# A change to a kernel

A Trainium2 kernel in raw Bass. Each change is traced through the code before it is run; then its result is given, and at the end why.

## The inputs

The reference program's inputs, by name, type and shape:

~~~text
x: float32 [6250, 256]
src: int32 [100000]
dst: int32 [100000]
L0_gnn_W1: float32 [6, 256, 256]
L0_gnn_b1: float32 [6, 256]
L0_gnn_g1: float32 [6, 256]
L0_gnn_be1: float32 [6, 256]
L0_gnn_W2: float32 [6, 256, 256]
L0_gnn_b2: float32 [6, 256]
L0_gnn_g2: float32 [6, 256]
L0_gnn_be2: float32 [6, 256]
L0_mix_kln_weight: float32 [8, 1, 32]
L0_mix_kln_bias: float32 [8, 1, 32]
L0_mix_vln_weight: float32 [8, 1, 32]
L0_mix_vln_bias: float32 [8, 1, 32]
L0_ffn_Wr: float32 [256, 8]
L0_ffn_br: float32 [8]
L0_ffn_W1: float32 [8, 256, 256]
L0_ffn_b1: float32 [8, 256]
L0_ffn_g1: float32 [8, 256]
L0_ffn_be1: float32 [8, 256]
L0_ffn_m1: float32 [8, 256]
L0_ffn_v1: float32 [8, 256]
L0_ffn_W2: float32 [8, 256, 256]
L0_ffn_b2: float32 [8, 256]
L0_ffn_g2: float32 [8, 256]
L0_ffn_be2: float32 [8, 256]
L0_ffn_m2: float32 [8, 256]
L0_ffn_v2: float32 [8, 256]
L0_ffn_Wo: float32 [8, 256, 256]
L0_ffn_bo: float32 [8, 256]
~~~

## The kernel

This version passes the check below. Parts that the changes do not touch are left out, as marked.

~~~python
from contextlib import ExitStack
import numpy as np
import concourse.bass as bass
from concourse import mybir
ALU = mybir.AluOpType
ACT = mybir.ActivationFunctionType
F32 = mybir.dt.float32
F16 = mybir.dt.float16
F8 = mybir.dt.float8e4
I32 = mybir.dt.int32
AX_X = mybir.AxisListType.X
N = 6250
D = 256
E = 100000
P = 128
NT = 49
LASTP = N - 48 * P
L = 6
CH = 480
# ... lines 20 to 27 left out
NDC = 9
STEPS = 196
# ... lines 30 to 35 left out
def plan_slots():
    slots = []
    for t in range(NDC, NCH):
# ... lines 39 to 41 left out
        for s in range(n):
            k0, k1 = max(P * s - P, 0), P * s + P - 1
            lo = max(0, int((k0 - 6.0 * np.sqrt(k0)) / 16) - 2)
            hi = min(w, int((k1 + 6.0 * np.sqrt(k1)) / 16) + 3)
            lo = min(lo, w - 32)
            slots.append((t, s, lo, hi - lo))
    return slots
SLOTS = plan_slots()
NSLOT = len(SLOTS)
# ... lines 51 to 56 stand in the diff
        self.h = nc.alloc_semaphore(name)
        self.n = 0
    def on(self, ins, k=1):
        ins.then_inc(self.h, k)
        self.n += k
        return (self, self.n)
# ... lines 63 to 65 left out
    def on(self, i, ins):
        return self.s[i % len(self.s)].on(ins, 16)
def build(nc, inp, cst, out):
    x, src, dst = inp["x"], inp["src"], inp["dst"]
    pe, dve, act, pool, sp = nc.tensor, nc.vector, nc.scalar, nc.gpsimd, nc.sync
    reached = {}
    def wait(eng, *toks):
        for tok in toks:
            if tok is None:
                continue
            s, v = tok
            key = (id(eng), id(s))
            if reached.get(key, 0) < v:
                eng.wait_ge(s.h, v)
                reached[key] = v
# ... lines 81 to 86 left out
    def at(name, shape, dt, off):
        return nc.alloc_sbuf_tensor_at(name, shape, dt, offset=off)
# ... lines 89 to 91 left out
    R_ZIN = region(2 * 3936)
    R_W = region(2 * 4096)
    PC = at("pieces", [P, NT, 512], F16, R_PC)
# ... lines 95 to 102 stand in the diff
    cf = small("cf", [P, 2 * P + DTILES + 9], F32)
    ident, bmask = cf[:, 0:P], cf[:, P:2 * P]
    wb5 = cf[:, 2 * P:2 * P + DTILES]
    slo = cf[:, 2 * P + DTILES:].rearrange("p (a b) -> p a b", a=3)
    ident8 = small("ident8", [P, P], F8)
    iota = small("iota", [P, 248], F16)
    SK = small("skey", [P, 3 * SROWS], F32)
    SI = small("ssrc", [P, 3 * SROWS], I32)
    ones16 = small("ones16", [P, 1], F16)
    ones32 = small("ones32", [P, P], F32)
    prm = small("prm", [P, 72], F32)
# ... lines 114 to 120 stand in the diff
    flagi = small("flagi", [P, 1], I32)
    wr = small("wr", [P, 2, 8], F32)
    brw = small("brw", [1, 8], F32)
    bo = small("bo_s", [8, D], F32)
    fp = small("fparam", [P, 2, 80], F32)
    fsc = small("fscale", [P, 2, 2, 16], F32)
    fscr = small("fscr", [P, 3, 16], F32)
    fq = fp[:, 0, 0:72].rearrange("p (a b) -> p a b", a=3)
    fio = fp[:, 0, 72:80]
    sc_bn1 = small("scb1", [P, 2, 4], F32)
    scaled = small("scaled", [P, 2, 2], F32)
    id16 = small("id16", [P, P], F16)
    SG_AT = pos["at"]
# ... lines 134 to 145 left out
    bank = [nc.alloc_psum_tensor(f"bank{i}", [P, 512], F32) for i in range(8)]
    psD, psG, psB, psT = bank[0:2], bank[2:4], bank[4:6], bank[6:8]
    def sig(name):
        return Sig(nc, name)
    s_const = sig("s_const")
    s_dve = sig("s_dve")
# ... lines 152 to 155 left out
    s_zin = sig("s_zin")
    s_g = sig("s_g")
    s_gev = sig("s_gev")
    s_act = sig("s_act")
# ... lines 160 to 162 left out
    s_misc = sig("s_misc")
    s_pool = sig("s_pool")
    s_w = Slots(nc, "s_w", 2)
# ... lines 166 to 170 left out
    def V(ins):
        return s_dve.on(ins)
    filler = [None]
    def vlink(tok):
        if filler[0] is not None:
            filler[0]()
        wait(dve, tok)
    def dram(name, shape, dt):
        return nc.dram_tensor(name, shape, dt, kind="Internal").ap()
# ... lines 180 to 208 left out
    t_const = (s_const, s_const.n)
    load_x(2)
    load_x(3)
    t_prm = sig("s_prm").on(sp.dma_start(prm[:, :], inp["gnn_params"]), 16)
    def prmcol(kind, l, h=None):
# ... lines 214 to 226 stand in the diff
        vlink(V(dve.tensor_tensor(a, y, y, ALU.mult)))
        vlink(V(dve.scalar_tensor_tensor(out=b, in0=a, scalar=-0.5, in1=v, op0=ALU.mult, op1=ALU.mult)))
        vlink(V(dve.scalar_tensor_tensor(out=y, in0=b, scalar=1.5, in1=y, op0=ALU.add, op1=ALU.mult)))
        vlink(V(dve.tensor_tensor(a, y, y, ALU.mult)))
        vlink(V(dve.tensor_tensor(b, a, v, ALU.mult)))
        vlink(V(dve.scalar_tensor_tensor(out=a, in0=b, scalar=-10.0 / 3.0, in1=b, op0=ALU.add, op1=ALU.mult)))
        t = V(dve.scalar_tensor_tensor(out=y, in0=a, scalar=5.0, in1=y, op0=ALU.add, op1=ALU.mult))
        vlink(t)
    def rsqrt(y, v, a, b):
        rsqrt_core(y, v, a, b)
        vlink(V(dve.tensor_scalar(y, y, 0.375, None, ALU.mult)))
# ... lines 238 to 243 stand in the diff
    t_m = []
    for j in range(7):
        t_m.append(V(dve.tensor_scalar(M[j][:, :], i5[:, :], F7f[:, j:j + 1], None, ALU.is_gt)))
    wait(pe, t_one)
    tiles = [(P * w, P) for w in range(DTILES)] + [(P * DTILES + SROWS * w, SROWS) for w in range(3)]
    for w, (o, k) in enumerate(tiles):
# ... lines 250 to 252 left out
    t_cnt = s_misc.on(ins)
    cwi = at("cwi", [P, 10], I32, A1 + 17984)
# ... lines 255 to 258 left out
    ps_free = {2: None, 3: None}
    def edge_rows():
        wait(dve, t_cnt, t_const)
# ... lines 262 to 283 left out
    key_tok = {}
    def keys_dve(w):
        g = GE_T[w]
        wait(dve, t_ge[w], t_const)
        hi, lo = kt[0][:, :].bitcast(I32), kt[1][:, :].bitcast(I32)
# ... lines 289 to 292 left out
        vlink(V(dve.scalar_tensor_tensor(out=kt[4][:, :], in0=hi, scalar=float(WD), in1=kt[2][:, :],
                                         op0=ALU.mult, op1=ALU.add)))
        vlink(V(dve.scalar_tensor_tensor(out=kt[5][:, :], in0=kt[2][:, :], scalar=float(WD - 1), in1=kt[3][:, :],
                                         op0=ALU.is_le, op1=ALU.mult)))
        V(dve.scalar_tensor_tensor(out=kt[2][:, :], in0=kt[4][:, :], scalar=1.0, in1=kt[5][:, :],
                                   op0=ALU.add, op1=ALU.mult))
        vlink(V(dve.scalar_tensor_tensor(out=kt[3][:, :], in0=lo, scalar=1.0, in1=kt[5][:, :],
                                         op0=ALU.add, op1=ALU.mult)))
        V(dve.tensor_tensor(kk0[:, 0, :], kt[2][:, 0:P], kt[2][:, P:2 * P], ALU.add))
        key_tok[("kk", w)] = V(dve.tensor_tensor(kk0[:, 1, :], kt[3][:, 0:P], kt[3][:, P:2 * P], ALU.add))
    def G(ins):
        return s_pool.on(ins)
    def glink(tok):
        wait(pool, tok)
    def key_bits(w):
        wait(dve, t_ge[w], key_tok.get(("kk", w - 2)) if w > 2 else None)
# ... lines 309 to 311 left out
    def keys_pool(w):
        hi, lo = phl[w % 2][:, 0, :], phl[w % 2][:, 1, :]
        r, b, c, d = (pkt[j][:, :] for j in range(4))
        wait(pool, key_tok[("bits", w)], t_ge[w], t_const, (s_pool, s_pool.n))
# ... lines 316 to 325 left out
        wait(pool, key_tok.get("tr"))
        G(pool.tensor_tensor(pkk[:, 0, :], b[:, 0:P], b[:, P:2 * P], ALU.add))
        key_tok[("kk", w)] = G(pool.tensor_tensor(pkk[:, 1, :], r[:, 0:P], r[:, P:2 * P], ALU.add))
    def keys_pe(w):
        kk = kk0 if w == 0 else pkk
        wait(pe, key_tok[("kk", w)], t_const, ps_free[2])
# ... lines 332 to 336 left out
        ps_free[2] = s_act.on(act.activation(KL[:, :, P * w:P * w + P],
                                             psG[0][:, 0:256].rearrange("p (a b) -> p a b", a=2), ACT.Copy))
        key_tok[w] = ps_free[2]
    def slot_keys(w):
        g, k = GE_T[DTILES + w], SROWS
        r, b, c, d = (pkt[j][:k, 0:P] for j in range(4))
        wait(pool, t_ge[DTILES + w], t_const, (s_pool, s_pool.n))
# ... lines 344 to 350 left out
        wait(pool, key_tok.get("tr"))
        G(pool.tensor_scalar(pkk[:k, 1, :], g[:k, 256:256 + P], float(N - 1), None, ALU.min))
        key_tok[("kk", "s")] = G(pool.tensor_tensor(pkk[:k, 0, :], r, smask[:k, w, :], ALU.mult))
    def slot_keys_pe(w):
        k, c0 = SROWS, SROWS * w
        wait(pe, key_tok[("kk", "s")], ps_free[3])
        pe.transpose(psG[1][:, 0:k], pkk[:k, 0, :], ident[:k, :k])
        key_tok["tr"] = s_misc.on(pe.transpose(psG[1][:, P:P + k], pkk[:k, 1, :], ident[:k, :k]))
        wait(act, key_tok["tr"])
        s_act.on(act.activation(SK[:, c0:c0 + k], psG[1][:, 0:k], ACT.Copy))
        ps_free[3] = s_act.on(act.activation(SI[:, c0:c0 + k], psG[1][:, P:P + k], ACT.Copy))
# ... lines 362 to 367 left out
    def window_onehot(w):
        wait(dve, key_tok[w // P], bmm_tok.get(w - RING))
# ... lines 370 to 375 left out
    def window_mm(w):
        pr, u = w // 2, w % 2
        ps, fr, r = win_bank(pr)
# ... lines 379 to 385 left out
    def pair_evac(pr, t, l=0):
# ... lines 387 to 389 left out
        ps, fr, r = win_bank(pr)
# ... lines 391 to 393 left out
    def slab_self(t, l=0):
# ... lines 395 to 398 left out
        for a in range(n0 // P, (n1 - 1) // P + 1):
            lo, hi = max(n0, a * P), min(n1, a * P + P)
            o = v[:, a, lo - n0:hi - n0]
            tok = V(dve.tensor_tensor(o, o, ident8[:, lo - a * P:hi - a * P], ALU.add, saturate=False))
        slab_ready[(0, t)] = tok
    def slab_store(t, l=0):
        wait(sp, slab_ready[(0, t)])
        tok = s_store.on(t, sp.dma_start(d_A[t, :, :], SL[slot(l, t)][:, 0:NT * width(t)]))
# ... lines 407 to 418 left out
    xn_stored, lo_tok, xu_tok, hi_tok, ln_tok = {}, {}, {}, {}, {}
    s_hst = sig("s_hst")
    h_stored = {l: [] for l in range(L)}
# ... lines 422 to 431 left out
    def ln_chain(u):
        a0, n, k = UNITS[u]
        y, v, a, b = (lnt[0][:k, 0:n], lnt[1][:k, 0:n], lnt[2][:k, 0:n], lns[u % 2][:k, 1, 0:n])
        wait(dve, xu_tok.get(u - 2))
# ... lines 436 to 440 left out
    def ln_apply(u):
# ... lines 442 to 444 left out
        for i in range(n):
            xu_tok[u] = s_act.on(act.activation(b[:k, i, :], b[:k, i, :], ACT.Identity,
                                                bias=lns[u % 2][:k, 1, i:i + 1], scale=lns[u % 2][:k, 0, i:i + 1]))
# ... lines 448 to 451 left out
    def ln_low(u):
        a0, n, k = UNITS[u]
        wait(dve, hi_tok[u])
        lo_tok[u] = s_lo.on(dve.tensor_tensor(PC[:k, a0:a0 + n, D:2 * D], xg[u % 4][:k, 0:n, :],
                                              PC[:k, a0:a0 + n, 0:D], ALU.subtract))
        wait(sp, lo_tok[u])
# ... lines 458 to 464 left out
    wait(dve, t_const)
# ... lines 466 to 475 left out
        for _ in range(n):
# ... lines 477 to 507 left out
    psD_free = [None, None]
    zin_free = [None, None]
    invq_tok = {}
    dense_tok = {}
    stat_tok = {}
    gemm_done = {}
    def dense_mm(l, t, s, first_wait):
        half, r = s // 98, s % 98
        a, q = r // 2, r % 2
        w = width(t)
        if s == 0:
            wait(pe, slab_ready[(l, t)], t_prm)
        if r == 0:
            wait(pe, psD_free[half])
        wait(pe, first_wait(a))
        k = rows(a)
        v = SL[slot(l, t)][:, 0:NT * w].rearrange("p (a x) -> p a x", a=NT)
        c = D * q + P * half
# ... lines 526 to 605 stand in the diff
                    if s in (10, 16, 22, 28):
                        gemm1_quarter(l, t - 1, (s - 10) // 6)
                if s == 100:
                    zin_evac(l, t, 0)
                dense_mm(l, t, s, first_wait if (t == 0 and s < 98) else lambda a: None)
            slab_free[slot(l, t)] = slab_free[slot(l, t)] + [dense_tok[(l, t, 1)]]
            nl, nt = divmod(NDC * l + t + 2, NDC)
            if nl > 0 and nl < L:
                slab_load(nl, nt)
# ... lines 615 to 620 stand in the diff
    SO = [at(f"so{i}", [P, 96], F16, SG_AT + 1024 * RINGS + 192 * i) for i in range(RINGS)]
    fetched, slot_done, slot_oh = {}, {}, {}
    psS_free = [None, None]
    psS_tok = {}
    def slot_fetch(l, i):
# ... lines 626 to 632 stand in the diff
        fetched[(l, i)] = s_fetch.on(r, pool.indirect_dma_start(
            out=SG[r][:, :], out_offset=None, in_=d_H[:, :],
            in_offset=bass.IndirectOffsetOnAxis(ap=SI[:, i:i + 1], axis=0)))
        wait(dve, free_, key_tok["slots"])
# ... lines 637 to 639 left out
    def psS(l):
        return psT if l == 0 else psB
    def slot_self(l, t):
        w = width(t)
        n0, n1 = CH * t, CH * t + w
        for half in range(2):
            wait(pe, psS_free[half], t_id16)
            if l == 0:
                wait(pe, psT_free[half])
            first = True
            for q in range(2):
                c = D * q + P * half
                for a in range(n0 // P, (n1 - 1) // P + 1):
                    lo, hi = max(n0, a * P), min(n1, a * P + P)
                    k = rows(a)
                    pe.matmul(psS(l)[half][:, lo - n0:hi - n0], PC[:k, a, c:c + P],
                              id16[:k, lo - a * P:hi - a * P], start=first, stop=False, skip_group_check=True)
                    first = False
    def slot_mm(l, i):
        t, s, lo, w = SLOTS[i]
        r = i % RINGS
        wait(pe, fetched[(l, i)], slot_oh[(l, i)])
        for half in range(2):
            for q in range(2):
                c = D * q + P * half
                ins = pe.matmul(psS(l)[half][:, lo:lo + w], SG[r][:, c:c + P], SO[r][:, 0:w], start=False,
                                stop=True, skip_group_check=True)
# ... lines 667 to 677 stand in the diff
    def sparse_side(l, todo, g0, g1):
        add = lambda g, f: todo.setdefault(int(g), []).append(f)
        add(max(0, g0 - 40), lambda: [slot_fetch(l, i) for i in range(LEAD)])
        per = (g1 - g0) / NSLOT
        for i, (t, s, lo, w) in enumerate(SLOTS):
            g = g0 + per * i
# ... lines 684 to 688 left out
            if i + 1 == NSLOT or SLOTS[i + 1][0] != t:
                add(g, lambda t=t, i=i: slot_evac(l, t, i))
                for q in range(4):
# ... lines 692 to 704 stand in the diff
                relu(i + 1)
# ... lines 706 to 713 stand in the diff
        w2_done[l] = g_tok[(l, 1, len(G2) - 1, 1)]
    w2_done = {}
    z_tok = {}
    def z_ready(l, c1):
        return z_tok[(l, [i for i, (c, w) in enumerate(G2) if c + w >= c1][0])]
    r_tok = {}
    bn1_tok = {}
    def h_group(l, j):
        c0, c1 = 512 * j, min(N, 512 * j + 512)
        wait(dve, z_ready(l, c1))
        for m in range(2):
            z = Z[:, m, c0:c1]
            aff_tok[(l, j)] = V(dve.tensor_scalar(z, z, scaled[:, m, 0:1], scaled[:, m, 1:2], ALU.mult, ALU.add))
# ... lines 727 to 739 left out
    def h_pair_out(l, j):
# ... lines 741 to 744 left out
        wait(act, tr_tok[(l, j)], dense_tok.get((l, NCH - 1, 1)))
        th = s_hi.on(act.activation(PC[:k, a:a + n, 0:D], i, ACT.Relu))
        wait(dve, th)
# ... lines 748 to 750 left out
        pc_tok[(l, j)] = psT_free[j % 2]
        if j % 2 == 1 or j == 24:
            a0 = 4 * (j // 2)
            wait(sp, pc_tok[(l, j)], slot_done.get((l, NSLOT - 1)))
# ... lines 755 to 760 left out
    pc_tok = {}
    def h_side(l):
        todo = {}
# ... lines 764 to 775 left out
    def build_side():
        todo = {}
        add = lambda g, f: todo.setdefault(int(g), []).append(f)
# ... lines 779 to 796 left out
    def flag_calc():
# ... lines 798 to 800 left out
        wait(dve, key_tok["mask"])
# ... lines 802 to 808 left out
        wait(pe, (s_dve, s_dve.n), psB_free[1])
# ... lines 810 to 832 left out
        for nm, t_ in (("kln_bias", kbr), ("vln_weight", vwr), ("vln_bias", vbr)):
# ... lines 834 to 853 left out
    def mix_load(g):
        wait(sp, mixb.get(("xcdone", g - 2)))
# ... lines 856 to 858 left out
    def mix_norm(g):
# ... lines 860 to 862 left out
        for i0, n, k in msegs(g):
# ... lines 864 to 872 left out
            wait(act, t, umm.get(g - 1))
# ... lines 874 to 881 left out
        for i0, n, k in msegs(g):
            hs = slice(8 * i0, 8 * i0 + 8 * n)
            V(dve.memset(u[:k, i0:i0 + n, :, P:P + 1], 1.0))
            for h in range(2):
                o = u[:k, i0:i0 + n, h, 0:P].rearrange("p i (h c) -> p i h c", c=32)
                i_ = xc[:k, i0:i0 + n, P * h:P * h + P].rearrange("p i (h c) -> p i h c", c=32)
                s_ = s4[:k, hs].rearrange("p (i h) -> p i h", h=8)[:, :, 4 * h:4 * h + 4]
# ... lines 889 to 931 left out
    def ffn_fold():
        wait(dve, mixb["par"])
        V(dve.tensor_scalar(brw[:, :], brw[:, :], 2048.0, None, ALU.mult))
        for q in range(2):
            b_, g_, be_, m_, v_ = (fp[:, q, 16 * j:16 * j + 16] for j in range(5))
# ... lines 937 to 943 left out
    def mixo_load(g):
        wait(sp, mixb.get(("trdone", g - 2)), mixb.get(("xcdone", 12)), (s_act, s_act.n) if g < 2 else None)
# ... lines 946 to 948 left out
        wait(sp, mstore.get(g - 2), (s_dve, s_dve.n) if g < 2 else None)
# ... lines 950 to 953 left out
    def mixo_a(a):
# ... lines 955 to 963 left out
        wait(act, t, xt_free.get(a - 2))
# ... lines 965 to 984 left out
    def mix_side1():
        todo = {}
        add = lambda g, f: todo.setdefault(g, []).append(f)
# ... lines 988 to 1000 left out
    def mix_side2():
        todo = {}
        add = lambda g, f: todo.setdefault(g, []).append(f)
# ... lines 1004 to 1012 left out
    wb_ = {}
# ... lines 1014 to 1024 left out
    def wload_(j, key):
        mat, e = divmod(j % 24, 8)
        wait(sp, wb_.get(("read", key, j - 4)))
        nm = ("W1", "W2", "Wo")[mat]
        wb_[("ld", key, j)] = s_wload.on(j, sp.dma_start(
            wb_["st"][j % 4][:, :, :], inp[f"L0_ffn_{nm}"][e].rearrange("(k p) n -> p k n", p=P)))
    def wmax(j):
        v = wb_["st"][j % 4][:, :, :].rearrange("p k n -> p (k n)")
        wait(dve, wb_[("ld", "m", j)])
        V(dve.tensor_reduce(wb_["a"][0][:, j:j + 1], v, AX_X, ALU.max))
        wb_[("read", "m", j)] = V(dve.tensor_reduce(wb_["a"][1][:, j:j + 1], v, AX_X, ALU.min))
    def over_partitions(q, n, key):
        def one():
            wait(pe, (s_dve, s_dve.n), psT_free[0])
            wb_[key] = s_misc.on(pe.transpose(psT[0][:n, 0:P], wb_["a"][q][:, 0:n], ident))
        def two():
            c = wb_["c"]
            wait(dve, wb_[key])
            t = V(dve.tensor_reduce(c[:n, 24:25], psT[0][:n, 0:P], AX_X, ALU.max))
            psT_free[0] = t
            vlink(t)
            wb_[key] = V(dve.tensor_scalar(c[:n, 0:n], ident[:n, 0:n], c[:n, 24:25], None, ALU.mult))
        def three():
            c = wb_["c"]
# ... lines 1049 to 1063 stand in the diff
        vlink(V(dve.tensor_scalar(a[1][:, :], a[1][:, :], -1.0, None, ALU.mult)))
        vlink(V(dve.tensor_tensor(a[0][:, :], a[0][:, :], a[1][:, :], ALU.max)))
    def wscale():
# ... lines 1067 to 1073 stand in the diff
        return t.unsqueeze(2).to_broadcast([P, 8, 2])
    def bound(q, rows_):
        a = wb_["a"]
        s_, b_ = fsc[:, q, 0, :], fsc[:, q, 1, :]
        vlink(V(dve.tensor_scalar(a[0][:, 0:16], s_, -1.0, None, ALU.mult)))
        vlink(V(dve.tensor_tensor(a[0][:, 0:16], a[0][:, 0:16], s_, ALU.max)))
        vlink(V(dve.tensor_tensor(pairs(a[0][:, 0:16]), pairs(a[0][:, 0:16]), spread(rows_), ALU.mult)))
        vlink(V(dve.tensor_scalar(a[1][:, 0:16], b_, -1.0, None, ALU.mult)))
        vlink(V(dve.tensor_tensor(a[1][:, 0:16], a[1][:, 0:16], b_, ALU.max)))
        vlink(V(dve.scalar_tensor_tensor(out=a[2][:, 0:16], in0=a[0][:, 0:16], scalar=257.0, in1=a[1][:, 0:16],
                                         op0=ALU.mult, op1=ALU.add)))
    def bound1():
        bound(0, fq[:, 2, 0:8])
    def bound2():
        a = wb_["a"]
# ... lines 1089 to 1095 stand in the diff
        vlink(V(dve.tensor_tensor(s_, s_, spread(a[2][:, 0:8]), ALU.mult)))
        vlink(V(dve.tensor_tensor(b_, b_, spread(a[2][:, 0:8]), ALU.mult)))
        vlink(V(dve.tensor_tensor(fq[:, 1, 8:16], fq[:, 1, 8:16], a[2][:, 8:16], ALU.mult)))
        vlink(V(dve.tensor_tensor(fq[:, 2, 8:16], fq[:, 2, 8:16], fq[:, 2, 0:8], ALU.mult)))
        bound(1, fq[:, 2, 8:16])
    def bound3():
        a = wb_["a"]
# ... lines 1103 to 1109 stand in the diff
        vlink(V(dve.tensor_tensor(b_, b_, spread(a[2][:, 0:8]), ALU.mult)))
        mixb["fold"] = V(dve.tensor_tensor(fio[:, :], fq[:, 1, 16:24], a[2][:, 8:16], ALU.mult))
    def wsplit(j):
        mat, e = divmod(j, 8)
        w_, p_ = wb_["st"][j % 4], wb_["pc"][j % 3]
        q = fq[:, 0, j:j + 1]
        wait(dve, wb_[("ld", "s", j)], wb_.get(("store", j - 3)))
        vlink(V(dve.tensor_scalar(p_[:, :, 0, :], w_[:, :, :], q, None, ALU.mult)))
        t = V(dve.scalar_tensor_tensor(out=p_[:, :, 1, :], in0=w_[:, :, :], scalar=q, in1=p_[:, :, 0, :],
                                       op0=ALU.mult, op1=ALU.subtract))
        wb_[("read", "s", j)] = t
# ... lines 1121 to 1123 left out
    def wprep_side3():
        todo = {}
        add = lambda g, f: todo.setdefault(g, []).append(f)
# ... lines 1127 to 1144 left out
    def wprep_side4():
        todo = {}
        add = lambda g, f: todo.setdefault(g, []).append(f)
# ... lines 1148 to 1154 left out
    def general(l):
# ... lines 1156 to 1167 left out
        acc_banks = [psD[0], psD[1], psB[0], psB[1], psT[0], psT[1]]
        gs = {q: nc.alloc_semaphore(f"s_gen{l}_{q}") for q in "vpgdax"}
        n = {q: 0 for q in gs}
        def on(q, ins, k=1):
            ins.then_inc(gs[q], k)
            n[q] += k
        def w(eng, q, v=None):
            eng.wait_ge(gs[q], n[q] if v is None else v)
        with nc.If(bad != 0):
            nc.all_engine_barrier()
            for tok in mstore.values():
                dve.wait_ge(tok[0].h, tok[1])
# ... lines 1180 to 1183 left out
            fullp = E // GE
            for t_, v_ in ((srcP, src), (dstP, dst)):
                on("d", sp.dma_start(t_[0:fullp, :], v_[0:fullp * GE].rearrange("(p c) -> p c", c=GE)), 16)
# ... lines 1187 to 1192 stand in the diff
            w(dve, "v")
            w(pe, "v")
            for t0 in range(0, NCH, 3):
                ts = list(range(t0, min(t0 + 3, NCH)))
                span = N - CH * t0 if ts[-1] == NCH - 1 else CH * len(ts)
                for j, t in enumerate(ts):
                    wd = width(t)
                    n0, n1 = CH * t, CH * t + wd
                    for half in range(2):
                        ps = acc_banks[2 * j + half]
                        pe.matmul(ps[:, 0:wd], zr[:, 0:P], zr[:, 0:wd], start=True, stop=False,
                                  skip_group_check=True)
                        for q in range(2):
                            c = D * q + P * half
                            for a in range(n0 // P, (n1 - 1) // P + 1):
                                lo, hi = max(n0, a * P), min(n1, a * P + P)
# ... lines 1209 to 1213 left out
                with nc.Fori(0, GE) as e:
# ... lines 1215 to 1229 left out
                    for j, t in enumerate(ts):
                        for half in range(2):
                            for q in range(2):
                                c = D * q + P * half
                                ins = pe.matmul(acc_banks[2 * j + half][:, 0:width(t)], gb[:, c:c + P],
                                                oh[:, CH * j:CH * j + width(t)], start=False, stop=False,
# ... lines 1236 to 1238 left out
                n["v"] += 3 * GE
                n["g"] += 16 * GE
                for j, t in enumerate(ts):
# ... lines 1242 to 1255 stand in the diff
                        on("v", dve.bn_stats(st[0][:, m, t, :], psG[m][:, 0:wd]))
                    w(act, "v")
                    for m in range(2):
                        on("a", act.activation(Z[:, m, CH * t:CH * t + wd], psG[m][:, 0:wd], ACT.Identity,
                                               bias=prmcol("b1", l, m)))
# ... lines 1261 to 1265 left out
    s_fw = sig("s_fw")
# ... lines 1267 to 1306 left out
    def mb_load(c):
        wait(sp, x1t.get(c - 3), *mstore.values())
        for i0, n, k in mems(c):
            mbt[c] = s_mb.on(c, sp.dma_start(fb["m"][c % 3][:k, i0:i0 + n, :], grows(d_M, c, i0, n, k)))
    def ffn_load():
        wait(sp, (s_dense, s_dense.n), *a_stored.values(), *[wb_[("store", j)] for j in (21, 22, 23)])
# ... lines 1313 to 1318 left out
        for _ in range(n):
            yield
    def prep(c):
# ... lines 1322 to 1324 left out
        wait(dve, z_ready(L - 1, c1))
# ... lines 1326 to 1356 left out
        wait(dve, t, ffn_tok.get("xn"))
        t = V(dve.tensor_scalar(v, fb["mv"][:, 0:n_, 1], 1e-5, None, ALU.add))
# ... lines 1359 to 1371 left out
                lambda: dve.scalar_tensor_tensor(out=nb, in0=fb["mv"][:, 0:n_, 0], scalar=-1.0, in1=y,
                                                 op0=ALU.mult, op1=ALU.mult))):
# ... lines 1374 to 1377 left out
        wait(act, t, ffn_tok.get(("xt", c - 2)))
        for i, a in enumerate(g_):
            k = rows(a)
            t = s_act.on(act.activation(fb["xn"][c % 2][:k, i, :], X1[:k, a, :], ACT.Identity,
                                        bias=fb["ln"][:k, i, 4:5], scale=fb["ln"][:k, i, 1:2]))
# ... lines 1383 to 1395 left out
        for h in range(2):
            wait(act, tt[h], ffn_tok.get(("p1", c - 2)))
# ... lines 1398 to 1431 left out
        t = each(lambda i, k, n: s_act.on(act.activation(r1[:k, i, :], r0[:k, i, :], ACT.Exp,
                                                         scale=1.0 / 2048.0)))
# ... lines 1434 to 1454 left out
        wait(act, t, ffn_tok.get("bo"))
# ... lines 1456 to 1479 left out
    def hidden(h, f, ps, q, e, m, n):
        b_, s_ = (fsc[:, q, j, 2 * e + m:2 * e + m + 1] for j in (1, 0))
        th = s_act.on(act.activation(h[:, m, 0, 0:n], ps[m][:, 0:n], ACT.Relu, bias=b_, scale=s_))
        tf = s_act.on(act.activation(f[m][:, 0:n], ps[m][:, 0:n], ACT.Relu, bias=b_, scale=s_))
        wait(dve, tf)
# ... lines 1485 to 1487 left out
    def expert1(c, e):
# ... lines 1489 to 1491 left out
        for m in range(2):
            wait(pe, hf1.get(m))
# ... lines 1494 to 1498 left out
            wait(act, t, mixb["fold"], ffn_tok.get("p2"))
# ... lines 1500 to 1502 left out
    def expert2(c, e):
# ... lines 1504 to 1506 left out
        for m in range(2):
            wait(pe, hf2.get(m))
            for j, (k, px, pw) in enumerate(PASSES):
                wait(pe, hs1[k][2 if px else 0])
# ... lines 1511 to 1514 left out
            wait(act, t, ffn_tok.get("p3"))
# ... lines 1516 to 1518 left out
    def expert3(c, e):
        a0 = group(c)[0]
        wait(pe, fb["fwwo"])
        for pr, (i0, nn, kr) in enumerate(subs(c)):
            wait(pe, psB_free[pr])
            for u in range(nn):
                i = i0 + u
                for j, (k, px, pw) in enumerate(PASSES):
                    wait(pe, hs2[k][2 if px else 0])
# ... lines 1528 to 1546 left out
    kbr, vwr, vbr = (at(f"mixrow{i}", [P, D], F32, R_KEEP + 1024 * i) for i in range(3))
# ... lines 1548 to 1551 left out
    bad = None
    for l in range(L):
# ... lines 1554 to 1570 stand in the diff
            bad = nc.values_load(flagi[0:1, 0:1], min_val=0, max_val=1)
        general(l)
        if l == L - 1:
            tail_setup()
            ffn_load()
            for c in range(3):
                mb_load(c)
# ... lines 1578 to 1593 stand in the diff
        next(steps[0], None)
    first = prep(0)
# ... lines 1596 to 1625 left out
    for i, (t, s, lo, w) in enumerate(SLOTS):
# ... lines 1627 to 1652 left out
def kernel(**inputs):
# ... lines 1654 to 1661 left out
    inp = {k: declare(k, v) for k, v in pack(inputs).items()}
# ... lines 1663 to 1667 left out
~~~

## The check

Each version is built for the chip and then run in the instruction-level simulator with its race detector on. The run must end, and the outputs must be finite and agree with the reference within bounds. A version can fail by a data race, a semaphore race, a deadlock, NaN or inf, wrong values, a read of memory that it has not written, or a refusal by the build. The simulator fills memory that was never written with NaN and refuses most reads of bytes that still belong to an earlier tile.

## Change 1, to the kernel above

~~~diff
--- before.py
+++ after.py
@@ -51,6 +51,14 @@
 SROWS = (NSLOT + 2) // 3
 CMPW = DTILES * P + 3 * SROWS
 RINGS = 10
+AGG = 2.0 ** -11
+def most_edges():
+    n = {}
+    for t, s, lo, w in SLOTS:
+        for c in range(lo, lo + w):
+            n[(t, c)] = n.get((t, c), 0) + P
+    return max(n.values())
+assert (1 + most_edges()) * 2.0 ** 15 * AGG < 65504
 LEAD = 8
 class Sig:
     def __init__(self, nc, name):
@@ -95,8 +103,11 @@
     X1 = at("x1", [P, NT, D], F32, R_PC)
     Z = at("z", [P, 2, N], F32, R_Z)
     SL = [at(f"slab{i}", [P, NT * 490], F8, R_SL + 24576 * i) for i in range(2)]
-    ZIN = [at(f"zin{i}", [P, 2, 490], F32, R_ZIN + 3936 * i) for i in range(2)]
-    WB = [at(f"wb{i}", [P, 2, 2, D], F32, R_W + 4096 * i) for i in range(2)]
+    ZIN = [at(f"zin{i}", [P, 2, 2, 490], F16, R_ZIN + 3936 * i) for i in range(2)]
+    ZF = [at(f"zf{i}", [P, 2, 490], F32, R_ZIN + 3936 * i) for i in range(2)]
+    W1P = [at(f"w1p{i}", [P, 2, 2, D], F16, R_W + 6144 * i) for i in range(2)]
+    W2P = at("w2p", [P, 2, 2, D], F16, R_W + 4096)
+    WS = at("wstage", [P, 2, D], F32, R_W + 2048)
     def small(name, shape, dt):
         size = int(np.prod(shape[1:])) * (4 if dt in (F32, I32) else 2 if dt == F16 else 1)
         return at(name, shape, dt, region(size))
@@ -114,7 +125,11 @@
     st = [small(f"st{i}", [P, 2, NCH + i, 6], F32) for i in range(2)]
     mb = small("mbias", [P, 2], F32)
     mv = small("mv", [P, 2, 2], F32)
-    sc = [small(f"sc{i}", [P, 2, 4], F32) for i in range(2)]
+    iq1 = small("iq1", [P, 12], F32)
+    iq2 = small("iq2", [P, 14], F32)
+    ctl = [small(f"ct{i}", [P, 2, 2], F32) for i in range(2)]
+    wm = small("wm", [P, 12], F32)
+    wmi = small("wmi", [P, 2], I32)
     scr = small("scr", [P, 16, 8], F32)
     scri = small("scri", [P, 8], I32)
     flagf = small("flagf", [P, 4], F32)
@@ -214,13 +229,6 @@
         j = {"b1": 0, "g1": 1, "be1": 2, "b2": 3, "g2": 4, "be2": 5}[kind]
         o = 12 * j + 2 * l
         return prm[:, o:o + 2] if h is None else prm[:, o + h:o + h + 1]
-    wload = {}
-    def load_w(l, after=None):
-        wait(sp, after)
-        for q, nm in ((0, "W1"), (1, "W2")):
-            wload[l] = s_w.on(l % 2, sp.dma_start(
-                WB[l % 2][:, q, :, :], inp[f"L0_gnn_{nm}"][l].rearrange("(k p) n -> p k n", p=P)))
-    load_w(0)
     def rsqrt_core(y, v, a, b):
         vlink(V(dve.tensor_scalar(a.bitcast(I32), v.bitcast(I32), 1, None, ALU.logical_shift_right)))
         vlink(V(dve.tensor_scalar(y.bitcast(I32), a.bitcast(I32), -1.0, 1597463007.0, ALU.mult, ALU.add)))
@@ -238,6 +246,7 @@
     M = [at(f"cmp{j}", [P, CMPW], F16, A1 + 2560 * j) for j in range(7)]
     t_one = V(dve.memset(ones16[:, :], 1.0))
     V(dve.memset(ones32[:, :], 1.0))
+    V(dve.memset(iq2[:, 0:2], 1.0 / 2048.0))
     wait(dve, t_f7)
     t = V(dve.tensor_copy(F7f[:, :], F7i[:, :]))
     wait(dve, t, t_c5)
@@ -526,80 +535,143 @@
         ins = pe.matmul(psD[half][:, 0:w], PC[:k, a, c:c + P], v[:k, a, :], start=(r == 0), stop=(r == 97))
         if r == 97:
             dense_tok[(l, t, half)] = s_dense.on(ins)
+    def zin_pieces(b, half, ps, w, tok):
+        hi, lo = (ZIN[b][:, half, q, 0:w] for q in range(2))
+        wait(act, tok, zin_free[b])
+        th = s_zin.on(act.activation(hi, ps[:, 0:w], ACT.Copy, scale=AGG))
+        wait(dve, th)
+        return s_dve.on(dve.scalar_tensor_tensor(out=lo, in0=ps[:, 0:w], scalar=AGG, in1=hi, op0=ALU.mult,
+                                                 op1=ALU.subtract))
     def zin_evac(l, t, half):
         w = width(t)
-        wait(dve, dense_tok[(l, t, half)], zin_free[0], *([] if l == 0 else [invq_tok[l]]))
-        scale = 1.0 / 2048.0 if l == 0 else sc[l % 2][:, half, 2:3]
-        psD_free[half] = s_zin.on(dve.tensor_scalar(ZIN[0][:, half, 0:w], psD[half][:, 0:w], scale,
-                                                    None, ALU.mult))
+        psD_free[half] = zin_pieces(0, half, psD[half], w, dense_tok[(l, t, half)])
     g_tok = {}
+    bank_open = [False]
     def gemm_pe(l, i, q, m, k, ps, ready, rhs, w):
-        wait(pe, wload[l], *ready)
+        wp = W1P[l % 2] if q == 0 else W2P
+        wait(pe, w_ready[(l, q)], *ready)
         if k == 0:
             wait(pe, ps_free.get(ps_id(ps)))
-        ins = pe.matmul(ps[:, 0:w], WB[l % 2][:, q, k, P * m:P * m + P], rhs, start=(k == 0), stop=(k == 1))
+        for j, (px, pw) in enumerate(((0, 0), (0, 1), (1, 0))):
+            ins = pe.matmul(ps[:, 0:w], wp[:, k, pw, P * m:P * m + P], rhs[px], start=(k == 0 and j == 0),
+                            stop=(k == 1 and j == 2))
         if k == 1:
             g_tok[(l, q, i, m)] = s_g.on(ins)
     def ps_id(ps):
         return [b_ is ps for b_ in bank].index(True)
     def gemm_out(l, c, q, m, ps, w, i, done):
         z = Z[:, m, c:c + w]
+        wait(act, w_ready[(l, q)])
         wait(dve, g_tok[(l, q, i, m)])
         stat_tok[(l, q)] = V(dve.bn_stats(st[q][:, m, i, :], ps[:, 0:w]))
         wait(act, stat_tok[(l, q)], done, t_prm)
         if l == 0:
             wait(act, *xn_stored.values(), lo_tok[7], key_tok[("kk", 6)], key_tok["slots"])
-        ps_free[ps_id(ps)] = s_gev.on(act.activation(z, ps[:, 0:w], ACT.Identity,
+        ps_free[ps_id(ps)] = s_gev.on(act.activation(z, ps[:, 0:w], ACT.Identity, scale=ctl[l % 2][:, q, 0:1],
                                                      bias=prmcol("b1" if q == 0 else "b2", l, m)))
     def gemm1_quarter(l, t, i):
         m, k = i // 2, i % 2
         w = width(t)
         b = 0 if t < NDC else 1
         src_tok = psS_tok[(l, t)] if b else psD_free[k]
-        gemm_pe(l, t, 0, m, k, psG[m], [src_tok] if i < 2 else [], ZIN[b][:, k, 0:w], w)
+        gemm_pe(l, t, 0, m, k, psG[m], [src_tok] if i < 2 else [], [ZIN[b][:, k, q, 0:w] for q in range(2)], w)
+        bank_open[0] = i == 2
         if i == 3:
             zin_free[b] = g_tok[(l, 0, t, 1)]
         if k == 1:
             gemm_out(l, CH * t, 0, m, psG[m], w, t, None)
     def bn_coeff(l, q, scale, shift, g, be):
-        wait(dve, stat_tok[(l, q)], t_prm)
+        wait(dve, stat_tok[(l, q)], t_prm, w_ready[(l, q)])
         for m in range(2):
             t = V(dve.bn_aggr(mv[:, m, :], st[q][:, m, :, :].rearrange("p a b -> p (a b)")))
         vlink(t)
         v, y, a, b = (scr[:, j, 0:2] for j in range(4))
-        V(dve.tensor_tensor(mb[:, :], mv[:, :, 0], prmcol("b1" if q == 0 else "b2", l), ALU.add))
-        vlink(V(dve.tensor_scalar(v, mv[:, :, 1], 1e-5, None, ALU.add)))
+        V(dve.scalar_tensor_tensor(out=mb[:, :], in0=mv[:, :, 0], scalar=ctl[l % 2][:, q, 0:1],
+                                   in1=prmcol("b1" if q == 0 else "b2", l), op0=ALU.mult, op1=ALU.add))
+        vlink(V(dve.tensor_scalar(v, mv[:, :, 1], ctl[l % 2][:, q, 1:2], 1e-5, ALU.mult, ALU.add)))
         rsqrt_core(y, v, a, b)
         vlink(V(dve.scalar_tensor_tensor(out=scale, in0=y, scalar=0.375, in1=g, op0=ALU.mult, op1=ALU.mult)))
         vlink(V(dve.tensor_tensor(a, mb[:, :], scale, ALU.mult)))
         t = V(dve.tensor_tensor(shift, be, a, ALU.subtract))
         vlink(t)
         return t
-    def power_scale(l):
-        d = sc[(l + 1) % 2]
-        b0, b1_, b2_ = (scr[:, j, 0:2] for j in (4, 5, 6))
-        ei = scri[:, 0:2]
+    def powers(b, q, iq, ei, t):
+        vlink(V(dve.tensor_scalar(ei, b.bitcast(I32), 23, None, ALU.logical_shift_right)))
+        vlink(V(dve.tensor_scalar(ei, ei, 20.0, None, ALU.max)))
+        vlink(V(dve.tensor_scalar(t, ei, -1.0, 268.0, ALU.mult, ALU.add)))
+        vlink(V(dve.tensor_scalar(ei, ei, -14.0, None, ALU.add)))
+        V(dve.tensor_scalar(q.bitcast(I32), t, 23, None, ALU.logical_shift_left))
+        vlink(V(dve.tensor_scalar(iq.bitcast(I32), ei, 23, None, ALU.logical_shift_left)))
+    def scale_norm(g0, be0, n, iq):
+        g, be = prm[:, g0:g0 + n], prm[:, be0:be0 + n]
+        flat = scr[:, 10:16, :].rearrange("p a b -> p (a b)")
+        a, b, c, d = (flat[:, 12 * j:12 * j + n] for j in range(4))
         wait(dve, t_prm)
-        vlink(V(dve.tensor_scalar(b1_, prmcol("g2", l), -1.0, None, ALU.mult)))
-        vlink(V(dve.tensor_tensor(b1_, b1_, prmcol("g2", l), ALU.max)))
-        vlink(V(dve.tensor_scalar(b2_, prmcol("be2", l), -1.0, None, ALU.mult)))
-        vlink(V(dve.tensor_tensor(b2_, b2_, prmcol("be2", l), ALU.max)))
-        vlink(V(dve.scalar_tensor_tensor(out=b0, in0=b1_, scalar=79.1, in1=b2_, op0=ALU.mult, op1=ALU.add)))
-        vlink(V(dve.tensor_scalar(ei, b0.bitcast(I32), 23, None, ALU.logical_shift_right)))
-        vlink(V(dve.tensor_scalar(ei, ei, 20.0, None, ALU.max)))
-        vlink(V(dve.tensor_scalar(scri[:, 2:4], ei, -1.0, 268.0, ALU.mult, ALU.add)))
-        vlink(V(dve.tensor_scalar(scri[:, 4:6], ei, -14.0, None, ALU.add)))
-        vlink(V(dve.tensor_scalar(d[:, :, 3].bitcast(I32), scri[:, 2:4], 23, None, ALU.logical_shift_left)))
-        invq_tok[l + 1] = V(dve.tensor_scalar(d[:, :, 2].bitcast(I32), scri[:, 4:6], 23, None,
-                                              ALU.logical_shift_left))
-        vlink(invq_tok[l + 1])
-        V(dve.tensor_tensor(d[:, :, 0], prmcol("g2", l), d[:, :, 3], ALU.mult))
-        V(dve.tensor_tensor(d[:, :, 1], prmcol("be2", l), d[:, :, 3], ALU.mult))
-    def aggregate(l, todo, first_wait):
+        vlink(V(dve.tensor_scalar(a, g, -1.0, None, ALU.mult)))
+        vlink(V(dve.tensor_tensor(a, a, g, ALU.max)))
+        vlink(V(dve.tensor_scalar(b, be, -1.0, None, ALU.mult)))
+        vlink(V(dve.tensor_tensor(b, b, be, ALU.max)))
+        vlink(V(dve.scalar_tensor_tensor(out=a, in0=a, scalar=79.1, in1=b, op0=ALU.mult, op1=ALU.add)))
+        powers(a, b, iq, c.bitcast(I32), d.bitcast(I32))
+        V(dve.tensor_tensor(g, g, b, ALU.mult))
+        vlink(V(dve.tensor_tensor(be, be, b, ALU.mult)))
+    def scale_norms():
+        scale_norm(12, 24, 12, iq1[:, 0:12])
+        scale_norm(48, 60, 10, iq2[:, 2:12])
+    w_ready = {}
+    s_wg = sig("s_wg")
+    w_read = [None]
+    def prepare_w(l, q):
+        iq = iq2[:, 2 * l:2 * l + 2] if q == 0 else iq1[:, 2 * l:2 * l + 2]
+        wp = W1P[l % 2] if q == 0 else W2P
+        got = {}
+        def load_():
+            wait(sp, w_read[0], lo_tok[7], key_tok["slots"])
+            got["t"] = s_wg.on(sp.dma_start(
+                WS[:, :, :], inp[f"L0_gnn_W{q + 1}"][l].rearrange("(k p) n -> p k n", p=P)), 16)
+        def extremes():
+            wait(dve, got["t"])
+            V(dve.tensor_reduce(wm[:, 0:2], WS[:, :, :], AX_X, ALU.max))
+            vlink(V(dve.tensor_reduce(wm[:, 2:4], WS[:, :, :], AX_X, ALU.min)))
+            vlink(V(dve.tensor_scalar(wm[:, 2:4], wm[:, 2:4], -1.0, None, ALU.mult)))
+            vlink(V(dve.tensor_tensor(wm[:, 0:2], wm[:, 0:2], wm[:, 2:4], ALU.max)))
+            vlink(V(dve.tensor_tensor(wm[:, 0:2], wm[:, 0:2], iq, ALU.mult)))
+            got["m"] = V(dve.tensor_tensor(wm[:, 4:5], wm[:, 0:1], wm[:, 1:2], ALU.max))
+        def turn():
+            wait(pe, got["m"], ps_free[3], t_const)
+            t = s_misc.on(pe.transpose(psG[1][0:1, 0:P], wm[:, 4:5], ident))
+            wait(dve, t)
+            got["m"] = V(dve.tensor_reduce(wm[0:1, 5:6], psG[1][0:1, 0:P], AX_X, ALU.max))
+            ps_free[3] = got["m"]
+        def spread_():
+            wait(pe, got["m"], ps_free[3])
+            t = s_misc.on(pe.matmul(psG[1][:, 0:1], ones32[0:1, :], wm[0:1, 5:6], start=True, stop=True))
+            wait(dve, t)
+            ps_free[3] = V(dve.tensor_copy(wm[:, 6:7], psG[1][:, 0:1]))
+            vlink(ps_free[3])
+        def scales():
+            powers(wm[:, 6:7], wm[:, 7:8], wm[:, 8:9], wmi[:, 0:1], wmi[:, 1:2])
+            vlink(V(dve.tensor_scalar(wm[:, 10:12], iq, wm[:, 7:8], None, ALU.mult)))
+            ct = ctl[l % 2]
+            wait(dve, w_used.get((l - 2, q)))
+            vlink(V(dve.tensor_scalar(ct[:, q, 0:1], wm[:, 8:9], 1.0 / AGG if q == 0 else 1.0, None, ALU.mult)))
+            vlink(V(dve.tensor_tensor(ct[:, q, 1:2], ct[:, q, 0:1], ct[:, q, 0:1], ALU.mult)))
+        def split(k):
+            wait(dve, w_used.get((l - 2 if q == 0 else l - 1, q)))
+            r = wm[:, 10 + k:11 + k]
+            vlink(V(dve.tensor_scalar(wp[:, k, 0, :], WS[:, k, :], r, None, ALU.mult)))
+            w_read[0] = V(dve.scalar_tensor_tensor(out=wp[:, k, 1, :], in0=WS[:, k, :], scalar=r,
+                                                   in1=wp[:, k, 0, :], op0=ALU.mult, op1=ALU.subtract))
+            w_ready[(l, q)] = w_read[0]
+        return [load_, extremes, turn, spread_, scales, lambda: split(0), lambda: split(1)]
+    w_used = {}
+    def aggregate(l, todo, later, first_wait):
         for t in range(NDC):
             for s in range(STEPS):
                 for f in todo.get(STEPS * t + s, ()):
                     f()
+                if later and STEPS * t + s >= later[0][0] and not bank_open[0]:
+                    later.pop(0)[1]()
                 if t > 0:
                     if s == 2:
                         zin_evac(l, t - 1, 1)
@@ -615,6 +687,7 @@
         zin_evac(l, NDC - 1, 1)
         for i in range(4):
             gemm1_quarter(l, NDC - 1, i)
+        assert not later
     s_fetch = Slots(nc, "s_fetch", RINGS)
     s_soh, s_smm = sig("s_soh"), sig("s_smm")
     SG = [at(f"sg{i}", [P, 512], F16, SG_AT + 1024 * i) for i in range(RINGS)]
@@ -626,7 +699,7 @@
         t, s, lo, w = SLOTS[i]
         r = i % RINGS
         free_ = slot_done.get((l, i - RINGS)) or slot_done.get((l - 1, last_of_ring[r]))
-        wait(pool, free_, h_stored[l][-1], key_tok["slots"])
+        wait(pool, free_, h_stored[l][-1], key_tok["slots"], w2_done.get(l - 1))
         if l == 0:
             wait(pool, xn_stored[3], xn_stored[7], lo_tok[7])
             wait(dve, xn_stored[3], xn_stored[7])
@@ -667,11 +740,8 @@
         slot_done[(l, i)] = s_smm.on(ins)
     def slot_evac(l, t, i):
         w = width(t)
-        wait(dve, slot_done[(l, i)], zin_free[1], *([] if l == 0 else [invq_tok[l]]))
         for half in range(2):
-            scale = 1.0 / 2048.0 if l == 0 else sc[l % 2][:, half, 2:3]
-            psS_free[half] = s_zin.on(dve.tensor_scalar(ZIN[1][:, half, 0:w], psS(l)[half][:, 0:w], scale,
-                                                        None, ALU.mult))
+            psS_free[half] = zin_pieces(1, half, psS(l)[half], w, slot_done[(l, i)])
             if l == 0:
                 psT_free[half] = psS_free[half]
         psS_tok[(l, t)] = psS_free[1]
@@ -692,13 +762,21 @@
                     add(g + 12 + 6 * q, lambda t=t, q=q: gemm1_quarter(l, t, q))
     G2 = [(0, 224)] + [(224 + 480 * i, 480) for i in range(12)] + [(5984, 266)]
     def second_product(l):
+        RP = [at(f"rp{l}_{i}", [P, 2, 2, CH], F16, SG_AT + 3840 * i) for i in range(2)]
         def relu(i):
             c, w = G2[i]
+            rp, f = RP[i % 2], ZF[i % 2]
             for m in range(2):
-                z = Z[:, m, c:c + w]
-                wait(act, bn1_tok[l], (s_gev, s_gev.n))
-                r_tok[(l, i)] = s_act.on(act.activation(z, z, ACT.Relu, bias=sc_bn1[:, m, 1:2],
-                                                        scale=sc_bn1[:, m, 0:1]))
+                z, b_, s_ = Z[:, m, c:c + w], sc_bn1[:, m, 1:2], sc_bn1[:, m, 0:1]
+                used = g_tok.get((l, 1, i - 2, 1))
+                wait(act, bn1_tok[l], (s_gev, s_gev.n), used, (s_smm, s_smm.n))
+                th = s_act.on(act.activation(rp[:, m, 0, 0:w], z, ACT.Relu, bias=b_, scale=s_))
+                wait(pool, bn1_tok[l], (s_gev, s_gev.n), r_tok.get((l, i - 2, m)), zin_free[0], zin_free[1])
+                tf = G(pool.tensor_scalar(f[:, m, 0:w], z, s_, b_, ALU.mult, ALU.add))
+                wait(dve, th, tf, used)
+                r_tok[(l, i, m)] = V(dve.scalar_tensor_tensor(out=rp[:, m, 1, 0:w], in0=f[:, m, 0:w], scalar=0.0,
+                                                              in1=rp[:, m, 0, 0:w], op0=ALU.max,
+                                                              op1=ALU.subtract))
         relu(0)
         for i, (c, w) in enumerate(G2):
             if i + 1 < len(G2):
@@ -706,8 +784,8 @@
             pair = psG if i % 2 == 0 else psD
             for m in range(2):
                 for k in range(2):
-                    gemm_pe(l, i, 1, m, k, pair[m], [r_tok[(l, i)], psD_free[0], psD_free[1]],
-                            Z[:, k, c:c + w], w)
+                    gemm_pe(l, i, 1, m, k, pair[m], [r_tok[(l, i, k)], psD_free[0], psD_free[1]],
+                            [RP[i % 2][:, k, q, 0:w] for q in range(2)], w)
             for m in range(2):
                 gemm_out(l, c, 1, m, pair[m], w, i, g_tok[(l, 1, i, 1)])
             z_tok[(l, i)] = (s_gev, s_gev.n)
@@ -1049,15 +1127,6 @@
             wait(pe, wb_[key], psT_free[1])
             wb_[key] = s_misc.on(pe.matmul(psT[1][:, 0:n], ones32[:n, :], c[:n, 0:n], start=True, stop=True))
         return one, two, three
-    def powers(b, q, iq):
-        n = int(b.shape[-1])
-        ei, t = wb_["i"][:, 0, 0:n], wb_["i"][:, 1, 0:n]
-        vlink(V(dve.tensor_scalar(ei, b.bitcast(I32), 23, None, ALU.logical_shift_right)))
-        vlink(V(dve.tensor_scalar(ei, ei, 20.0, None, ALU.max)))
-        vlink(V(dve.tensor_scalar(t, ei, -1.0, 268.0, ALU.mult, ALU.add)))
-        vlink(V(dve.tensor_scalar(ei, ei, -14.0, None, ALU.add)))
-        V(dve.tensor_scalar(q.bitcast(I32), t, 23, None, ALU.logical_shift_left))
-        vlink(V(dve.tensor_scalar(iq.bitcast(I32), ei, 23, None, ALU.logical_shift_left)))
     def wmax_end():
         a = wb_["a"]
         vlink((s_dve, s_dve.n))
@@ -1067,7 +1136,7 @@
         wait(dve, wb_["m24"])
         psT_free[1] = V(dve.tensor_copy(fq[:, 2, :], psT[1][:, 0:24]))
         vlink(psT_free[1])
-        powers(fq[:, 2, :], fq[:, 0, :], fq[:, 1, :])
+        powers(fq[:, 2, :], fq[:, 0, :], fq[:, 1, :], wb_["i"][:, 0, :], wb_["i"][:, 1, :])
     def pairs(t):
         return t.rearrange("p (e m) -> p e m", m=2)
     def spread(t):
@@ -1089,7 +1158,7 @@
         wait(dve, wb_["m16a"])
         psT_free[1] = V(dve.tensor_reduce(fq[:, 2, 0:8], pairs(psT[1][:, 0:16]), AX_X, ALU.max))
         vlink(psT_free[1])
-        powers(fq[:, 2, 0:8], a[2][:, 0:8], a[2][:, 8:16])
+        powers(fq[:, 2, 0:8], a[2][:, 0:8], a[2][:, 8:16], wb_["i"][:, 0, 0:8], wb_["i"][:, 1, 0:8])
         s_, b_ = (pairs(fsc[:, 0, j, :]) for j in range(2))
         vlink(V(dve.tensor_scalar(a[0][:, 0:8], fq[:, 1, 0:8], 1.0 / 2048.0, None, ALU.mult)))
         vlink(V(dve.tensor_tensor(s_, s_, spread(a[0][:, 0:8]), ALU.mult)))
@@ -1103,7 +1172,7 @@
         wait(dve, wb_["m16b"])
         psT_free[1] = V(dve.tensor_reduce(fq[:, 2, 0:8], pairs(psT[1][:, 0:16]), AX_X, ALU.max))
         vlink(psT_free[1])
-        powers(fq[:, 2, 0:8], a[2][:, 0:8], a[2][:, 8:16])
+        powers(fq[:, 2, 0:8], a[2][:, 0:8], a[2][:, 8:16], wb_["i"][:, 0, 0:8], wb_["i"][:, 1, 0:8])
         s_, b_ = (pairs(fsc[:, 1, j, :]) for j in range(2))
         vlink(V(dve.tensor_tensor(s_, s_, spread(fq[:, 1, 8:16]), ALU.mult)))
         vlink(V(dve.tensor_tensor(s_, s_, spread(a[2][:, 0:8]), ALU.mult)))
@@ -1187,6 +1256,8 @@
                 on("d", sp.dma_start(t_[fullp:P, 0:E - fullp * GE],
                                      v_[fullp * GE:E].rearrange("(p c) -> p c", p=1)), 16)
             on("d", sp.dma_start(io[:, :], cst["iota"].partition_broadcast(P)), 16)
+            on("d", sp.dma_start(WS[:, :, :], inp["L0_gnn_W1"][l].rearrange("(k p) n -> p k n", p=P)), 16)
+            on("v", dve.memset(ctl[l % 2][:, 0, :], 1.0))
             w(dve, "d")
             w(pool, "d")
             on("v", dve.tensor_copy(dstF[:, :], dstP[:, :]))
@@ -1242,14 +1313,13 @@
                     wd = width(t)
                     w(dve, "p")
                     for half in range(2):
-                        scale = 1.0 / 2048.0 if l == 0 else sc[l % 2][:, half, 2:3]
-                        on("v", dve.tensor_scalar(ZIN[0][:, half, 0:wd], acc_banks[2 * j + half][:, 0:wd], scale,
-                                                  None, ALU.mult))
+                        on("v", dve.tensor_scalar(ZF[0][:, half, 0:wd], acc_banks[2 * j + half][:, 0:wd],
+                                                  iq2[:, 2 * l + half:2 * l + half + 1], None, ALU.mult))
                     w(pe, "v")
                     for m in range(2):
                         for k in range(2):
-                            ins = pe.matmul(psG[m][:, 0:wd], WB[l % 2][:, 0, k, P * m:P * m + P],
-                                            ZIN[0][:, k, 0:wd], start=(k == 0), stop=(k == 1))
+                            ins = pe.matmul(psG[m][:, 0:wd], WS[:, k, P * m:P * m + P],
+                                            ZF[0][:, k, 0:wd], start=(k == 0), stop=(k == 1))
                     on("p", ins)
                     w(dve, "p")
                     for m in range(2):
@@ -1554,17 +1624,19 @@
         if l == 0:
             todo = build_side()
             sparse_side(0, todo, 60, STEPS * NDC - 100)
-            todo.setdefault(STEPS * (NDC - 1) + 100, []).append(lambda: power_scale(0))
-            aggregate(l, todo, lambda a: lo_tok[a // 7 if a < 42 else 6 if a < 48 else 7])
+            later = [(8 + 16 * i, f) for i, f in enumerate(prepare_w(0, 0))]
+            later += [(STEPS + 60 + 20 * i, f) for i, f in enumerate(
+                [scale_norms] + prepare_w(0, 1) + prepare_w(1, 0))]
+            aggregate(l, todo, later, lambda a: lo_tok[a // 7 if a < 42 else 6 if a < 48 else 7])
         else:
             todo = h_side(l - 1)
             more = {1: mix_side1, 2: mix_side2, 3: wprep_side3, 4: wprep_side4}.get(l, dict)
             for q, fs in more().items():
                 todo.setdefault(q, []).extend(fs)
             sparse_side(l, todo, 150, STEPS * NDC - 60)
-            if l + 1 < L:
-                todo.setdefault(140, []).append(lambda: power_scale(l))
-            aggregate(l, todo, lambda a: pc_tok[(l - 1, a // 2)])
+            later = [(STEPS + 60 + 20 * i, f) for i, f in enumerate(
+                prepare_w(l, 1) + (prepare_w(l + 1, 0) if l + 1 < L else []))]
+            aggregate(l, todo, later, lambda a: pc_tok[(l - 1, a // 2)])
         if l == 0:
             for e in (pe, dve, act, pool, sp):
                 wait(e, key_tok["flag"])
@@ -1578,16 +1650,11 @@
         for m in range(2):
             ps_free[m] = psD_free[m]
         bn1_tok[l] = bn_coeff(l, 0, sc_bn1[:, :, 0], sc_bn1[:, :, 1], prmcol("g1", l), prmcol("be1", l))
+        w_used[(l, 0)] = bn1_tok[l]
         second_product(l)
-        if l + 1 < L:
-            load_w(l + 1, after=w2_done[l - 1] if l > 0 else lo_tok[7])
         for m in range(2):
             psD_free[m] = ps_free[m]
-        if l + 1 < L:
-            d = sc[(l + 1) % 2]
-            bn_coeff(l, 1, scaled[:, :, 0], scaled[:, :, 1], d[:, :, 0], d[:, :, 1])
-        else:
-            bn_coeff(l, 1, scaled[:, :, 0], scaled[:, :, 1], prmcol("g2", l), prmcol("be2", l))
+        w_used[(l, 1)] = bn_coeff(l, 1, scaled[:, :, 0], scaled[:, :, 1], prmcol("g2", l), prmcol("be2", l))
     hf1[0], hf1[1], hf2[0], hf2[1] = psD_free[0], psD_free[1], ps_free[2], ps_free[3]
     steps = [iter(())]
     def between():
~~~

### Trace

1. Hunks in order.
 - `AGG`, `most_edges` and an assert.
 - `ZIN` becomes F16 pairs, with `ZF` F32 on the same bytes. `WB` becomes `W1P`, `W2P`, `WS`.
 - `sc` is replaced by `iq1`, `iq2`, `ctl`, `wm`, `wmi`.
 - `load_w` goes, and a memset of `iq2[:, 0:2]` comes.
 - `zin_pieces`, three-pass `gemm_pe`, `ctl` scaling in `gemm_out` and `bn_coeff`, `powers`, `scale_norm`, `prepare_w`, and `later` with `bank_open`.
 - `slot_fetch` waits on `w2_done`. `slot_evac` uses the pieces.
 - `second_product` uses `RP` on the SG bytes and `ZF` written by Pool.
 - `powers` calls change. `general` uses `WS` and `ZF`. The driver builds `later` and sets `w_used`.

2. Bytes. `R_W` holds 8192. A `[P,2,2,256]` F16 tile is 2048 bytes: W1P0 0..2048, WS 2048..4096, W2P 4096..6144, W1P1 6144..8192. They are disjoint and full. ZIN is 2·2·490·2 = 3920, under 3936; ZF is 3920. RP is 2·2·480·2 = 3840, two make 7680, below the 10240 of ten SG rings, so SO at +10240 is untouched. The small tiles' own bytes, before any rounding, grow by roughly 130; the total cannot be formed.

3. Does the assert hold? It needs 16·(1+n) < 65504, so n at most 4092, or 31 overlapping slots. A late slot near k=7680 is, before clipping to w, about 12·88/16+5, plus 16, close to 87 columns, and slots advance 8 columns. Up to 14 overlap, where the clips pile up the last slots, giving 1792. It holds.

4. `zin_pieces`, first trip l=0,t=0,half=0 at s=100. ACT does `wait(act, tok, zin_free[b])` and writes hi from bank 0. DVE does `wait(dve, th)` and reads the same bank, so no bank conflict. The returned DVE token covers ACT's read, and PE waits on it through `psD_free` and `src_tok`. For b=1, `psS_tok` is half 1's token, a later count on `s_dve`, so both halves are covered. The lo write follows th, which follows `zin_free`. `s_zin` is now incremented by ACT in the printed lines only.

5. Are weights ready? `prepare_w(0,0)` runs at 8, 24, ..., 104; the first dense quarter is at 196+10 = 206, and the first slot evacuation needs about 60 slots. `w_ready[(0,0)]` exists first. `load_` at step 8 names `lo_tok[7]` and `key_tok["slots"]`; `slot_fetch` at step 20 names the latter, but the line that sets it is left out. `wait(sp, ...)` names tokens already emitted, so no cycle follows. Layer l's q=1 weights and l+1's q=0 weights are closed by `assert not later`: 14 pieces from 256 by 20 end at 516, far under 1764.

6. WS reuse: `load_` waits on `w_read[0]`, which is split(1)'s token when the next load is emitted; DVE is the only reader outside `general`. W2P reuse waits on `w_used[(l-1,1)]`, a `bn_coeff` token; that chain waited on `stat_tok`, which waited on every `g_tok`, so PE has read W2P. W1P[l%2] waits on l-2 likewise. ctl's ACT readers finish before later DVE work through `s_gev`, `th` and `z_ready`.

7. wm chain: reduces, `vlink`, the product, then PE transpose of `wm[:, 4:5]` into row 0 of bank 3 after `ps_free[3]`. DVE reads it after t, and PE broadcasts through `ones32[0:1, :]` with K=1. Each read is linked. The operands are fp32 on both sides and legal. `powers` writes `wm[:, 7:8]` and `wm[:, 8:9]`, and the link on the last covers the first by count.

8. Could `turn` break an open sum in psG[1]? The group spans quarters 2 and 3; `bank_open[0] = i == 2` holds `later` back. A slot quarter 0 between dense quarters 2 and 3 would clear the flag early. The lines that place slot quarters are printed, but those that set the number of slots are left out. Two quarter sequences less than 6 steps apart would have mixed sums in psG already, but at about 6 to 18 steps apart only this early clearing is left. It stays a small open risk.

9. Arithmetic. `powers` gives q exponent 268-e and iq exponent e-14, so q·iq = 1 and bound·q lies under 2^15. PSUM holds h·q·AGG times W·iq·qw, which is hW·AGG·qw; ctl is iqw/AGG. That restores hW. For l=0, iq is 1/2048 against x scaled by 2048. For q=1, iq1 matches scaled g1 and be1. Variance uses ctl squared and mean uses ctl, both before the epsilon and bias. `scale_norm(48, 60, 10, ...)` scales layers 0..4, leaving layer 5 raw as the tail had it. Flat scratch is 48 floats, four by 12. fp16 residues reach 2^-24 steps, small against values near 0.1 to 30.

10. In-place scaling of prm at step 256: b1 and b2, which ACT reads, are other columns. `bn_coeff` reads g and be much later, behind linked DVE tokens. No printed reader wants the raw g1.

11. `second_product`, i=0: ACT waits bn1, `s_gev`, `s_smm`, so RP cannot overwrite an SG row still read. Pool waits both `zin_free` before ZF. DVE waits th and tf. i=2: `used` is g_tok of i=0, and Pool waits `r_tok(l,0,m)`. i=13, w=266: same. `gemm_out` rewrites Z only after PE consumed the pieces, and so after Pool's read. Next layer's fetch into SG waits `w2_done[l-1]`; the Trainium skill's TensorE page has matmuls complete in program order, so that token covers the earlier ones. Next ZIN writes follow dense tokens behind `psD_free`, from i=13.

12. Last layer: `ffn_load` and `mb_load` are issued before `second_product`, so would they write RP's bytes? ffn weights are 24·2048 = 49152, exactly the two slabs, and the wait names `s_dense` and `a_stored`. The place of `fb["m"]` is left out; its wait on `mstore` points to mix buffers. Unproved but plausible.

13. `general`: WS gets W1 with "d" waited, ctl is 1.0, ZF is fp32 scaled by `iq2`; the sum equals hW. PE waits "v". Nothing is left unwritten. GPSIMD touches only SBUF operands in the new code, which the Trainium skill's PSUM page requires.

14. Weighing: no certain fault appears. The riskiest new access is RP over SG, closed by `(s_smm, s_smm.n)` and `w2_done.get(l - 1)`. Remaining doubt lies in the `bank_open` flag, hidden tail overlays and any hidden use of `sc`. The forecast is a pass.

Verdict before the run: it passes the check (chance of passing: 77 in 100).

### Result

The version passed the check.

## Why change 1 passed

A near version read memory that it had not written, or went out of bounds:

~~~text
RuntimeError: Attempt to read data for sbuf tensor iq2_75 (id: 32) accessed memory that's uninitialized
~~~

From that version to this one:

~~~diff
--- before.py
+++ after.py
@@ -247,4 +247,5 @@
     t_one = V(dve.memset(ones16[:, :], 1.0))
     V(dve.memset(ones32[:, :], 1.0))
+    V(dve.memset(iq2[:, 0:2], 1.0 / 2048.0))
     wait(dve, t_f7)
     t = V(dve.tensor_copy(F7f[:, :], F7i[:, :]))
@@ -616,5 +617,4 @@
         vlink(V(dve.tensor_tensor(be, be, b, ALU.mult)))
     def scale_norms():
-        V(dve.memset(iq2[:, 0:2], 1.0 / 2048.0))
         scale_norm(12, 24, 12, iq1[:, 0:12])
         scale_norm(48, 60, 10, iq2[:, 2:12])
~~~

The weak place is `iq2[:, 0:2]`, layer 0's inverse scale. In layer 0 `prepare_w(0, 0)` binds `iq = iq2[:, 0:2]`, and its pieces are issued at `8 + 16 * i`. `extremes`, at step 24, reads it in `dve.tensor_tensor(wm[:, 0:2], wm[:, 0:2], iq, ALU.mult)`. `scale_norms` is first in the list that starts at `STEPS + 60`, which is 256.

The near version wrote those two columns only inside `scale_norms`, 232 steps too late. The message names `iq2_75` and uninitialized memory. It gives no instruction, but the first read of `iq2` that the printed lines issue is the multiply in `extremes`.

Here `V(dve.memset(iq2[:, 0:2], 1.0 / 2048.0))` stands in the setup. The copy to `F7f` follows it on the same counter, and `wait(dve, t, t_c5)` waits for that copy's higher count. This also orders the memset before every later DVE read, which matters because the Trainium skill's VectorE page says DRAIN does not make a same-engine read-after-write safe.

Columns 2:12 serve layers 1 to 5. `scale_norms` writes them before the first piece of `prepare_w(1, 0)`.

The deciding rule, that bytes must be written before they are read, comes from the message and the stated check.

The trace in hindsight. The forecast was right. No step decided the real risk: step 1 lists the memset and step 9 uses the value 1/2048, but nothing compares the memset's place with the read at step 24. Step 5 came nearest, counting the pieces at 8 to 104 without asking who had written `iq2`.

Step 5 is false in "14 pieces from 256 by 20 end at 516" for layer 0: there `[scale_norms]` makes 15, ending at 536. Layers 1 to 4 have 14.

Steps 5, 8 and 12 rested partly on left-out lines. The pass settles, for the simulator, the `bank_open` doubt, the tail overlays and any leftover use of `sc`. Chip behaviour was not run.

To carry over. When a change adds an early consumer of a scale table whose entries are filled by different routines, set the issue step of each column's first write against its first read, the constant-filled columns included.
